# A change to a kernel

A Trainium2 kernel in Tile for eight cores. Each change is traced through the code before it is run; then its result is given, and at the end why.

## The inputs

From the reference program:

~~~python
kernel_name = 'mk_sandwich_d1_jaxref_r4_ea11cb'
~~~

The reference program's inputs, by name, type and shape, before any split over the cores:

~~~text
L0_attn_x: bfloat16 [4, 2048, 256]
L0_attn_weight_qkv: bfloat16 [256, 768]
L0_attn_out_w: bfloat16 [256, 256]
L0_attn_out_b: bfloat16 [256]
L0_ffn_W_r: bfloat16 [256, 256]
L0_ffn_W_k: bfloat16 [256, 256]
L0_ffn_W_v: bfloat16 [256, 256]
L0_ffn_mu_r: bfloat16 [256]
L0_ffn_mu_k: bfloat16 [256]
~~~

## The kernel

This version passes the check below.

~~~python
import numpy as np
import concourse.bass as bass
from concourse import mybir
from concourse.libnrt import PhysicalAddress, get_dma_mask_from_physical, logical_to_physical_core_id
F32 = mybir.dt.float32
BF16 = mybir.dt.bfloat16
I32 = mybir.dt.int32
ACT = mybir.ActivationFunctionType
ALU = mybir.AluOpType
AX = mybir.AxisListType
PE, DVE, POOL, ACTE = (mybir.EngineType.PE, mybir.EngineType.DVE, mybir.EngineType.Pool, mybir.EngineType.Activation)
def input_shard_spec():
    return {"L0_attn_x": (("core_a", "core_b"), "hbm", None)}
def route(arm, target):
    base = arm.logical - arm.logical % 8
    odd = arm.node_id_4 & 1
    src = logical_to_physical_core_id(arm.logical, odd, trn_type="TRN2")
    dst = logical_to_physical_core_id(base + target, odd, trn_type="TRN2")
    return PhysicalAddress.from_phys(dst).pnc, arm.pa.rid, get_dma_mask_from_physical(src, dst)
def engines(mask):
    return bin(mask).count("1")
def kernel(tc, ins, outs):
    nc = tc.nc
    x = ins["L0_attn_x"]
    out = outs[0]
    EPS = 1e-5
    BLOCKS = [(4, 5), (6, 7), (0, 1), (2, 3)]
    S_LIMIT = 28.0
    XN_NORM = 16.1
    GUARD = (S_LIMIT / XN_NORM) ** 2
    with (
        tc.sbuf_pool(name="sb", bufs=1) as sb,
        tc.sbuf_pool(name="wk", bufs=3) as wk,
        tc.sbuf_pool(name="pp", bufs=4) as pp,
        tc.psum_pool(name="ps", bufs=2) as ps,
    ):
        xk_o = sb.tile([128, 2, 8, 128], BF16, name="xk_o")
        xk_p = sb.tile([128, 2, 8, 128], BF16, name="xk_p")
        v_o = sb.tile([128, 8, 258], BF16, name="v_o")
        v_p = sb.tile([128, 8, 258], BF16, name="v_p")
        bnd = sb.tile([128, 256], BF16, name="bnd")
        recv = sb.tile([128, 8, 8, 256], BF16, name="recv")
        x_sb = sb.tile([128, 8, 256], BF16, name="x_sb")
        xr = x[0].rearrange("(p j) c -> p j c", j=8)
        nc.sync.dma_start(out=x_sb[:, 4:8, :], in_=xr[:, 4:8, :])
        nc.sync.dma_start(out=x_sb[:, 0:4, :], in_=xr[:, 0:4, :])
        wqkv = sb.tile([128, 2, 768], BF16, name="wqkv")
        wqkv_d = ins["L0_attn_weight_qkv"].rearrange("(a p) d -> p a d", p=128)
        nc.scalar.dma_start(out=wqkv[:, :, 0:512], in_=wqkv_d[:, :, 0:512])
        nc.scalar.dma_start(out=wqkv[:, :, 512:768], in_=wqkv_d[:, :, 512:768])
        wo = sb.tile([128, 2, 256], BF16, name="wo")
        nc.scalar.dma_start(out=wo[:], in_=ins["L0_attn_out_w"].rearrange("(a p) d -> p a d", p=128))
        nc.vector.memset(bnd[0:1, :], 0.0)
        ident = sb.tile([128, 128], BF16, name="ident")
        nc.gpsimd.memset(ident[:], 0.0)
        nc.gpsimd.affine_select(out=ident[:], in_=ident[:], compare_op=ALU.not_equal, fill=1.0, base=0,
                                pattern=[[-1, 128]], channel_multiplier=1)
        drop = sb.tile([128, 2, 256], BF16, name="drop")
        nc.vector.memset(drop[:, 0, 128:256], 0.0)
        nc.vector.tensor_copy(out=drop[:, 0, 0:128], in_=ident[:])
        last = sb.tile([128, 128], BF16, name="last")
        nc.vector.tensor_scalar(last[:], ident[:, 127:128].to_broadcast([128, 128]), -1.0, None, ALU.mult)
        nc.vector.tensor_copy(out=drop[:, 1, 0:128], in_=last[:])
        nc.vector.tensor_tensor(out=drop[:, 1, 128:256], in0=last[:], in1=ident[:], op=ALU.add)
        cent = sb.tile([128, 2, 256], BF16, name="cent")
        nc.vector.memset(cent[:], -1.0 / 256.0)
        for a in range(2):
            nc.vector.tensor_scalar(cent[:, a, a * 128:(a + 1) * 128], ident[:], -1.0 / 256.0, None, ALU.add)
        ones = sb.tile([128, 128], BF16, name="ones")
        nc.vector.memset(ones[:], 1.0)
        mhalf = sb.tile([128, 16], F32, name="mhalf")
        nc.gpsimd.memset(mhalf[:], -0.5)
        xn = sb.tile([128, 8, 256], BF16, name="xn")
        nc.gpsimd.memset(xn[:, :, 255:256], 1.0)
        nc.gpsimd.memset(v_o[:, :, 256:257], 1.0)
        nc.gpsimd.memset(v_o[:, :, 257:258], 0.0)
        b_t = sb.tile([128, 2, 128], BF16, name="b_t")
        nc.gpsimd.memset(b_t[:], 0.0)
        with nc.allow_non_contiguous_dma(reason="small vectors, one element per partition"):
            nc.scalar.dma_start(out=b_t[:, :, 127:128], in_=ins["L0_attn_out_b"].rearrange("(a p o) -> p a o", p=128, o=1))
            mu_bf = sb.tile([128, 2, 2], BF16, name="mu_bf")
            nc.sync.dma_start(out=mu_bf[:, 0, :], in_=ins["L0_ffn_mu_r"].rearrange("(a p) -> p a", p=128))
            nc.sync.dma_start(out=mu_bf[:, 1, :], in_=ins["L0_ffn_mu_k"].rearrange("(a p) -> p a", p=128))
        wf = sb.tile([128, 3, 2, 256], BF16, name="wf")
        for i, n in enumerate(("L0_ffn_W_r", "L0_ffn_W_k", "L0_ffn_W_v")):
            nc.sync.dma_start(out=wf[:, i], in_=ins[n].rearrange("(a p) d -> p a d", p=128))
        pid = nc.sync.partition_id()
        mu = sb.tile([128, 2, 2], F32, name="mu")
        nc.gpsimd.tensor_copy(out=mu[:], in_=mu_bf[:])
        cc_ctx = tc.collective(replica_groups=[list(range(8))],
                               shared_outs=[xk_p[:], v_p[:], bnd[0:1, :], recv[:]], sems=7)
        cc = cc_ctx.__enter__()
        s_xk, s_v, s_bnd, *s_out = cc.sems
        def rstd_pow(dst, var, eps, n):
            t = wk.tile([128, 16], F32, name="rs_t")
            nc.gpsimd.tensor_scalar(t[:, :n], var, eps, None, ALU.add)
            nc.gpsimd.tensor_tensor(out=dst, in0=t[:, :n], in1=mhalf[:, :n], op=ALU.pow)
        mv1 = sb.tile([128, 8, 2], F32, name="mv1")
        rs1 = sb.tile([128, 8], F32, name="rs1")
        def ln1(p0, n):
            for p in range(p0, p0 + n):
                st = wk.tile([128, 6], F32, name="st1")
                nc.vector.bn_stats(out=st[:], in_=x_sb[:, p, :])
                nc.vector.bn_aggr(out=mv1[:, p, :], in_=st[:])
            rstd_pow(rs1[:, p0:p0 + n], mv1[:, p0:p0 + n, 1], EPS, n)
            for p in range(p0, p0 + n):
                nc.vector.tensor_scalar(xn[:, p, 0:255], x_sb[:, p, 0:255], mv1[:, p, 0:1], rs1[:, p:p + 1],
                                        ALU.subtract, ALU.mult)
            pt = ps.tile([128, 2, n, 128], BF16, name="xT_ps", tag="m")
            for p in range(n):
                for c in range(2):
                    nc.tensor.transpose(out=pt[:, c, p, :], in_=xn[:, p0 + p, c * 128:(c + 1) * 128], identity=ident[:])
            nc.scalar.copy(out=xk_o[:, :, p0:p0 + n, :], in_=pt[:])
        def weight_T(srcs, rhs):
            pts = []
            for s in srcs:
                pt = ps.tile([128, 2, 256], F32, name="wT_ps", tag="m")
                for k in range(2):
                    for a in range(2):
                        nc.tensor.matmul(pt[:, k, :], lhsT=s[:, a, k * 128:(k + 1) * 128], rhs=rhs[:, a, :],
                                         start=(a == 0), stop=(a == 1))
                pts.append(pt)
            return pts
        def contract_d(i0, i1, extra=None):
            pt = ps.tile([128, 2, 256], F32, name="g_ps", tag="m")
            for a in range(2):
                for d in range(2):
                    nc.tensor.matmul(pt[:, a, :], lhsT=wT[:, i0, d, a * 128:(a + 1) * 128], rhs=wT[:, i1, d, :],
                                     start=(d == 0), stop=(d == 1 and not (extra and a == 1)))
            if extra:
                for e in range(2):
                    nc.tensor.matmul(pt[:, 1, :], lhsT=b_t[:, e, :], rhs=cent[:, e, :], start=False, stop=(e == 1))
            return pt
        wT = sb.tile([128, 4, 2, 256], BF16, name="wT")
        G = sb.tile([128, 2, 256], BF16, name="G")
        Wvo = sb.tile([128, 2, 256], BF16, name="Wvo")
        QgT = sb.tile([128, 2, 8, 128], BF16, name="QgT")
        def qg(p0, n):
            for c2 in range(2):
                qp = ps.tile([128, n, 128], F32, name="q_ps", tag="m")
                for c1 in range(2):
                    nc.tensor.matmul(qp[:], lhsT=G[:, c1, c2 * 128:(c2 + 1) * 128], rhs=xk_o[:, c1, p0:p0 + n, :],
                                     start=(c1 == 0), stop=(c1 == 1))
                nc.scalar.copy(out=QgT[:, c2, p0:p0 + n, :], in_=qp[:])
        def vproj(p0):
            vp = ps.tile([128, 2, 256], F32, name="v_ps", tag="m")
            for p in range(2):
                for c in range(2):
                    nc.tensor.matmul(vp[:, p, :], lhsT=xk_o[:, c, p0 + p, :], rhs=Wvo[:, c, :],
                                     start=(c == 0), stop=(c == 1))
            nc.scalar.copy(out=v_o[:, p0:p0 + 2, 0:256], in_=vp[:])
        ln1(4, 2)
        for i, pt in enumerate(weight_T([wqkv[:, :, 0:256], wqkv[:, :, 256:512]], drop)):
            nc.scalar.copy(out=wT[:, i], in_=pt[:])
        g_ps = contract_d(0, 1)
        nc.scalar.activation(out=G[:], in_=g_ps[:], func=ACT.Copy, scale=1.0 / 16.0)
        ln1(6, 2)
        qg(4, 2)
        ln1(0, 4)
        (pt,) = weight_T([wqkv[:, :, 512:768]], drop)
        nc.scalar.copy(out=wT[:, 2], in_=pt[:])
        (pt,) = weight_T([wo], cent)
        nc.scalar.copy(out=wT[:, 3], in_=pt[:])
        vo_ps = contract_d(2, 3, extra=True)
        nc.scalar.copy(out=Wvo[:], in_=vo_ps[:])
        for arm in tc.SwitchCoreId([POOL], n=512):
            pnc, rid, mask = route(arm, arm.logical % 8 ^ 1)
            cc.remote_dma(xk_p[:], xk_o[:], remote_sem=s_xk, pid=pnc, routing_id=rid, dma_engine_mask=mask)
            cc.wait_inc(s_xk, engines(mask), acquire=[xk_p[:]])
        for p in range(0, 8, 2):
            vproj(p)
        for arm in tc.SwitchCoreId([POOL], n=512):
            pnc, rid, mask = route(arm, arm.logical % 8 ^ 1)
            cc.remote_dma(v_p[:], v_o[:], remote_sem=s_v, pid=pnc, routing_id=rid, dma_engine_mask=mask)
            cc.wait_inc(s_v, engines(mask), acquire=[v_p[:]])
        for p in (6, 0, 2):
            qg(p, 2)
        wfT = sb.tile([128, 3, 2, 256], BF16, name="wfT")
        for i0, n in ((0, 2), (2, 1)):
            pt = ps.tile([128, n, 2, 256], BF16, name="wfT_ps", tag="m")
            for i in range(n):
                for a in range(2):
                    for k in range(2):
                        nc.tensor.transpose(out=pt[:, i, k, a * 128:(a + 1) * 128],
                                            in_=wf[:, i0 + i, a, k * 128:(k + 1) * 128], identity=ident[:])
            nc.scalar.copy(out=wfT[:, i0:i0 + n], in_=pt[:])
        x1 = sb.tile([128, 8, 256], BF16, name="x1")
        xn1T = sb.tile([128, 2, 9, 128], BF16, name="xn1T")
        y_sb = sb.tile([128, 8, 256], BF16, name="y_sb")
        def attention(q0):
            acc = [ps.tile([128, 257], F32, name=f"acc{i}", tag=f"acc{i}") for i in range(2)]
            pts = {}
            def qk(kk):
                s = ps.tile([128, 2, 256], F32, name="s_ps", tag="s")
                keys = xk_o if kk < 4 else xk_p
                for i in range(2):
                    for c in range(2):
                        nc.tensor.matmul(s[:, i, :], lhsT=keys[:, c, 2 * (kk % 4) + i, :], rhs=QgT[:, c, q0:q0 + 2, :],
                                         start=(c == 0), stop=(c == 1))
                pt = pp.tile([128, 2, 256], BF16, name="pT")
                nc.scalar.activation(out=pt[:], in_=s[:], func=ACT.Exp)
                pts[kk] = pt
            def pv(kk):
                pt = pts.pop(kk)
                vals = v_o if kk < 4 else v_p
                for i in range(2):
                    for t in range(2):
                        nc.tensor.matmul(acc[t][:], lhsT=pt[:, i, t * 128:(t + 1) * 128],
                                         rhs=vals[:, 2 * (kk % 4) + i, 0:257],
                                         start=(kk == 0 and i == 0), stop=(kk == 7 and i == 1))
            qk(0)
            for kk in range(1, 8):
                qk(kk)
                pv(kk - 1)
            pv(7)
            return acc
        def post(q0, acc):
            mv = wk.tile([128, 2, 2], F32, name="mv2")
            v2 = wk.tile([128, 2], F32, name="v2")
            l_sb = wk.tile([128, 2], F32, name="l_sb")
            for t in range(2):
                st = wk.tile([128, 6], F32, name="st2")
                nc.vector.bn_stats(out=st[:], in_=acc[t][:, 0:256])
                nc.vector.bn_aggr(out=mv[:, t, :], in_=st[:])
                nc.vector.tensor_copy(out=l_sb[:, t:t + 1], in_=acc[t][:, 256:257])
            nc.vector.tensor_tensor(out=l_sb[:], in0=l_sb[:], in1=l_sb[:], op=ALU.mult)
            nc.vector.scalar_tensor_tensor(out=v2[:], in0=l_sb[:], scalar=EPS, in1=mv[:, :, 1], op0=ALU.mult, op1=ALU.add)
            rs = wk.tile([128, 2], F32, name="rs2")
            nc.gpsimd.tensor_tensor(out=rs[:], in0=v2[:], in1=mhalf[:, 0:2], op=ALU.pow)
            mv3 = wk.tile([128, 2, 2], F32, name="mv3")
            xn1 = wk.tile([128, 2, 256], BF16, name="xn1")
            for t in range(2):
                j = q0 + t
                nc.vector.scalar_tensor_tensor(out=x1[:, j, :], in0=acc[t][:, 0:256], scalar=rs[:, t:t + 1],
                                               in1=x_sb[:, j, :], op0=ALU.mult, op1=ALU.add)
                st = wk.tile([128, 6], F32, name="st3")
                nc.vector.bn_stats(out=st[:], in_=x1[:, j, :])
                nc.vector.bn_aggr(out=mv3[:, t, :], in_=st[:])
            rs3 = wk.tile([128, 2], F32, name="rs3")
            rstd_pow(rs3[:], mv3[:, :, 1], EPS, 2)
            j0 = q0
            pt = ps.tile([128, 2, 2, 128], BF16, name="x1T_ps", tag="m")
            for t in range(2):
                j = q0 + t
                nc.vector.tensor_scalar(xn1[:, t, :], x1[:, j, :], mv3[:, t, 0:1], rs3[:, t:t + 1],
                                        ALU.subtract, ALU.mult)
                for c in range(2):
                    nc.tensor.transpose(out=pt[:, c, t, :], in_=xn1[:, t, c * 128:(c + 1) * 128], identity=ident[:])
            nc.scalar.copy(out=xn1T[:, :, j0 + 1:j0 + 3, :], in_=pt[:])
            if j0 == 6:
                nc.scalar.copy(out=xn1T[:, :, 0, 1:128], in_=pt[:, :, 1, 0:127])
            return xn1
        def ffn(j0, n):
            xp = xn1T[:, :, j0:j0 + n, :]
            xc = xn1T[:, :, j0 + 1:j0 + 1 + n, :]
            d = wk.tile([128, 2, 2, 128], BF16, name="ffn_d")
            nc.vector.tensor_tensor(out=d[:, :, :n], in0=xc, in1=xp, op=ALU.subtract)
            mix = wk.tile([128, 2, 2, 2, 128], BF16, name="ffn_mix")
            for m in range(2):
                for c in range(2):
                    nc.vector.scalar_tensor_tensor(out=mix[:, m, c, :n], in0=d[:, c, :n], scalar=mu[:, m, c:c + 1],
                                                   in1=xp[:, c], op0=ALU.mult, op1=ALU.add)
            kp = ps.tile([128, 2, 2, 128], F32, name="k_ps", tag="m")
            for e in range(2):
                for c in range(2):
                    nc.tensor.matmul(kp[:, e, :n, :], lhsT=wfT[:, 1, c, e * 128:(e + 1) * 128], rhs=mix[:, 1, c, :n],
                                     start=(c == 0), stop=(c == 1))
            kr = wk.tile([128, 2, 2, 128], BF16, name="kr")
            nc.scalar.activation(out=kr[:, :, :n], in_=kp[:, :, :n], func=ACT.Relu)
            ka = wk.tile([128, 2, 2, 128], BF16, name="ka")
            nc.vector.tensor_tensor(out=ka[:, :, :n], in0=kr[:, :, :n], in1=kr[:, :, :n], op=ALU.mult)
            rp = ps.tile([128, 2, 256], F32, name="r_ps", tag="m")
            for t in range(n):
                for c in range(2):
                    nc.tensor.matmul(rp[:, t, :], lhsT=mix[:, 0, c, t, :], rhs=wfT[:, 0, c, :],
                                     start=(c == 0), stop=(c == 1))
            th = wk.tile([128, 2, 256], BF16, name="th")
            nc.scalar.activation(out=th[:, :n], in_=rp[:, :n], func=ACT.Tanh, scale=0.5)
            vp = ps.tile([128, 2, 256], F32, name="vv_ps", tag="m")
            for t in range(n):
                for c in range(2):
                    nc.tensor.matmul(vp[:, t, :], lhsT=ka[:, c, t, :], rhs=wfT[:, 2, c, :],
                                     start=(c == 0), stop=(c == 1))
            z = wk.tile([128, 2, 256], BF16, name="z")
            nc.vector.scalar_tensor_tensor(out=z[:, :n], in0=th[:, :n], scalar=1.0, in1=vp[:, :n], op0=ALU.add, op1=ALU.mult)
            mv = wk.tile([128, 2, 2], F32, name="mv4")
            for t in range(n):
                st = wk.tile([128, 6], F32, name="st4")
                nc.vector.bn_stats(out=st[:], in_=z[:, t, :])
                nc.vector.bn_aggr(out=mv[:, t, :], in_=st[:])
            rs = wk.tile([128, 2], F32, name="rs4")
            rstd_pow(rs[:, :n], mv[:, :n, 1], 4 * EPS, n)
            yn = wk.tile([128, 2, 256], BF16, name="yn")
            for t in range(n):
                nc.vector.tensor_scalar(yn[:, t, :], z[:, t, :], mv[:, t, 0:1], rs[:, t:t + 1], ALU.subtract, ALU.mult)
            nc.vector.tensor_tensor(out=y_sb[:, j0:j0 + n], in0=yn[:, :n], in1=x1[:, j0:j0 + n], op=ALU.add)
        of = out.rearrange("b s c -> (b s) c").rearrange("(r p j) c -> p r j c", r=8, p=128, j=8)
        def send(j0, n, sem):
            for arm in tc.SwitchCoreId([POOL], n=512):
                rank = arm.logical % 8
                if rank:
                    pnc, rid, mask = route(arm, 0)
                    cc.remote_dma(recv[:, rank, j0:j0 + n, :], y_sb[:, j0:j0 + n, :], remote_sem=sem, pid=pnc,
                                  routing_id=rid, dma_engine_mask=mask)
                else:
                    total = 0
                    base = arm.logical - rank
                    odd = arm.node_id_4 & 1
                    ph = [logical_to_physical_core_id(base + r, odd, trn_type="TRN2") for r in range(8)]
                    total = sum(engines(get_dma_mask_from_physical(ph[r], ph[0])) for r in range(1, 8))
                    cc.wait_inc(sem, total, acquire=[recv[:, :, j0:j0 + n, :]])
            nc.sync.dma_start(out=of[:, 0, j0:j0 + n, :], in_=y_sb[:, j0:j0 + n, :])
            nc.sync.dma_start(out=of[:, 1:8, j0:j0 + n, :], in_=recv[:, 1:8, j0:j0 + n, :], cond=(pid == 0))
        for q0, _ in BLOCKS:
            acc = attention(q0)
            xn1 = post(q0, acc)
            if q0 == 4:
                ffn(5, 1)
            elif q0 == 6:
                for arm in tc.SwitchCoreId([POOL], n=512):
                    rank = arm.logical % 8
                    if rank % 2 == 0:
                        pnc, rid, mask = route(arm, rank ^ 1)
                        cc.remote_dma(bnd[0:1, :], xn1[127:128, 1, :], remote_sem=s_bnd, pid=pnc, routing_id=rid,
                                      dma_engine_mask=1)
                    else:
                        cc.wait_inc(s_bnd, 1, acquire=[bnd[0:1, :]])
                ffn(6, 2)
                send(5, 3, s_out[0])
            elif q0 == 0:
                bp = ps.tile([128, 2], F32, name="b_ps", tag="m")
                for c in range(2):
                    nc.tensor.matmul(bp[:, c:c + 1], lhsT=bnd[0:1, c * 128:(c + 1) * 128], rhs=ones[0:1, 0:1],
                                     start=True, stop=True)
                nc.scalar.copy(out=xn1T[:, :, 0, 0:1], in_=bp[:].unsqueeze(2))
                ffn(0, 2)
                send(0, 2, s_out[1])
            else:
                ffn(2, 1)
                ffn(3, 2)
                send(2, 3, s_out[2])
        cc_ctx.__exit__(None, None, None)
~~~

## The check

Each version is built for the chip and then run in the instruction-level simulator with its race detector on. The run must end, and the outputs must be finite and agree with the reference within bounds. A version can fail by a data race, a semaphore race, a deadlock, NaN or inf, wrong values, a read of memory that it has not written, or a refusal by the build. The simulator fills memory that was never written with NaN and refuses most reads of bytes that still belong to an earlier tile. Tile gives a tile its slot at its first write; tiles of one tag take their slots in the order in which the code first writes them, while other ready work may be reordered; a deadlock over slots is found when the kernel is built.

## Change 1, to the kernel above

~~~diff
--- before.py
+++ after.py
@@ -24,7 +24,7 @@
     x = ins["L0_attn_x"]
     out = outs[0]
     EPS = 1e-5
-    BLOCKS = [(4, 5), (6, 7), (0, 1), (2, 3)]
+    BLOCKS = [(4, 2), (6, 2), (0, 2), (2, 1), (3, 1)]
     S_LIMIT = 28.0
     XN_NORM = 16.1
     GUARD = (S_LIMIT / XN_NORM) ** 2
@@ -50,24 +50,28 @@
         nc.scalar.dma_start(out=wqkv[:, :, 512:768], in_=wqkv_d[:, :, 512:768])
         wo = sb.tile([128, 2, 256], BF16, name="wo")
         nc.scalar.dma_start(out=wo[:], in_=ins["L0_attn_out_w"].rearrange("(a p) d -> p a d", p=128))
-        nc.vector.memset(bnd[0:1, :], 0.0)
+        warm = sb.tile([128, 512], BF16, name="warm")
+        nc.vector.memset(warm[:], 0.0)
         ident = sb.tile([128, 128], BF16, name="ident")
-        nc.gpsimd.memset(ident[:], 0.0)
-        nc.gpsimd.affine_select(out=ident[:], in_=ident[:], compare_op=ALU.not_equal, fill=1.0, base=0,
-                                pattern=[[-1, 128]], channel_multiplier=1)
+        nc.vector.memset(ident[:], 0.0)
         drop = sb.tile([128, 2, 256], BF16, name="drop")
-        nc.vector.memset(drop[:, 0, 128:256], 0.0)
-        nc.vector.tensor_copy(out=drop[:, 0, 0:128], in_=ident[:])
-        last = sb.tile([128, 128], BF16, name="last")
-        nc.vector.tensor_scalar(last[:], ident[:, 127:128].to_broadcast([128, 128]), -1.0, None, ALU.mult)
-        nc.vector.tensor_copy(out=drop[:, 1, 0:128], in_=last[:])
-        nc.vector.tensor_tensor(out=drop[:, 1, 128:256], in0=last[:], in1=ident[:], op=ALU.add)
+        nc.vector.memset(drop[:], 0.0)
         cent = sb.tile([128, 2, 256], BF16, name="cent")
         nc.vector.memset(cent[:], -1.0 / 256.0)
-        for a in range(2):
-            nc.vector.tensor_scalar(cent[:, a, a * 128:(a + 1) * 128], ident[:], -1.0 / 256.0, None, ALU.add)
+        nc.vector.memset(bnd[0:1, :], 0.0)
         ones = sb.tile([128, 128], BF16, name="ones")
         nc.vector.memset(ones[:], 1.0)
+        def diagonal(ap, n, fill):
+            nc.gpsimd.affine_select(out=ap, in_=ap, compare_op=ALU.not_equal, fill=fill, base=0,
+                                    pattern=[[-1, n]], channel_multiplier=1)
+        diagonal(drop[:, 0, 0:128], 128, 1.0)
+        diagonal(drop[:, 1, 128:255], 127, 1.0)
+        nc.gpsimd.affine_select(out=drop[:, 1, 0:255], in_=drop[:, 1, 0:255], compare_op=ALU.not_equal, fill=-1.0,
+                                base=-127, pattern=[[0, 255]], channel_multiplier=1)
+        diagonal(ident[:], 128, 1.0)
+        wps = ps.tile([128, 512], F32, name="warm_ps", tag="m")
+        for _ in range(9):
+            nc.tensor.matmul(wps[:], lhsT=warm[:, 0:128], rhs=warm[:], start=True, stop=True)
         mhalf = sb.tile([128, 16], F32, name="mhalf")
         nc.gpsimd.memset(mhalf[:], -0.5)
         xn = sb.tile([128, 8, 256], BF16, name="xn")
@@ -76,6 +80,8 @@
         nc.gpsimd.memset(v_o[:, :, 257:258], 0.0)
         b_t = sb.tile([128, 2, 128], BF16, name="b_t")
         nc.gpsimd.memset(b_t[:], 0.0)
+        for a in range(2):
+            diagonal(cent[:, a, a * 128:(a + 1) * 128], 128, 255.0 / 256.0)
         with nc.allow_non_contiguous_dma(reason="small vectors, one element per partition"):
             nc.scalar.dma_start(out=b_t[:, :, 127:128], in_=ins["L0_attn_out_b"].rearrange("(a p o) -> p a o", p=128, o=1))
             mu_bf = sb.tile([128, 2, 2], BF16, name="mu_bf")
@@ -86,15 +92,12 @@
             nc.sync.dma_start(out=wf[:, i], in_=ins[n].rearrange("(a p) d -> p a d", p=128))
         pid = nc.sync.partition_id()
         mu = sb.tile([128, 2, 2], F32, name="mu")
-        nc.gpsimd.tensor_copy(out=mu[:], in_=mu_bf[:])
         cc_ctx = tc.collective(replica_groups=[list(range(8))],
                                shared_outs=[xk_p[:], v_p[:], bnd[0:1, :], recv[:]], sems=7)
         cc = cc_ctx.__enter__()
         s_xk, s_v, s_bnd, *s_out = cc.sems
         def rstd_pow(dst, var, eps, n):
-            t = wk.tile([128, 16], F32, name="rs_t")
-            nc.gpsimd.tensor_scalar(t[:, :n], var, eps, None, ALU.add)
-            nc.gpsimd.tensor_tensor(out=dst, in0=t[:, :n], in1=mhalf[:, :n], op=ALU.pow)
+            nc.gpsimd.tensor_scalar(dst, var, eps, -0.5, ALU.add, ALU.pow)
         mv1 = sb.tile([128, 8, 2], F32, name="mv1")
         rs1 = sb.tile([128, 8], F32, name="rs1")
         def ln1(p0, n):
@@ -148,7 +151,7 @@
                 for c in range(2):
                     nc.tensor.matmul(vp[:, p, :], lhsT=xk_o[:, c, p0 + p, :], rhs=Wvo[:, c, :],
                                      start=(c == 0), stop=(c == 1))
-            nc.scalar.copy(out=v_o[:, p0:p0 + 2, 0:256], in_=vp[:])
+            nc.vector.tensor_copy(out=v_o[:, p0:p0 + 2, 0:256], in_=vp[:])
         ln1(4, 2)
         for i, pt in enumerate(weight_T([wqkv[:, :, 0:256], wqkv[:, :, 256:512]], drop)):
             nc.scalar.copy(out=wT[:, i], in_=pt[:])
@@ -175,6 +178,9 @@
             cc.wait_inc(s_v, engines(mask), acquire=[v_p[:]])
         for p in (6, 0, 2):
             qg(p, 2)
+        nc.gpsimd.tensor_copy(out=mu[:], in_=mu_bf[:])
+        nu = sb.tile([128, 2, 2], F32, name="nu")
+        nc.gpsimd.tensor_scalar(nu[:], mu[:], -1.0, 1.0, ALU.mult, ALU.add)
         wfT = sb.tile([128, 3, 2, 256], BF16, name="wfT")
         for i0, n in ((0, 2), (2, 1)):
             pt = ps.tile([128, n, 2, 256], BF16, name="wfT_ps", tag="m")
@@ -183,53 +189,62 @@
                     for k in range(2):
                         nc.tensor.transpose(out=pt[:, i, k, a * 128:(a + 1) * 128],
                                             in_=wf[:, i0 + i, a, k * 128:(k + 1) * 128], identity=ident[:])
-            nc.scalar.copy(out=wfT[:, i0:i0 + n], in_=pt[:])
+            nc.vector.tensor_copy(out=wfT[:, i0:i0 + n], in_=pt[:])
+        wmix = sb.tile([128, 2, 2, 2, 256], BF16, name="wmix")
+        for m in range(2):
+            for c in range(2):
+                nc.gpsimd.tensor_scalar(wmix[:, m, 0, c, :], wfT[:, m, c, :], mu[:, m, c:c + 1], None, ALU.mult)
+                nc.gpsimd.tensor_scalar(wmix[:, m, 1, c, :], wfT[:, m, c, :], nu[:, m, c:c + 1], None, ALU.mult)
         x1 = sb.tile([128, 8, 256], BF16, name="x1")
         xn1T = sb.tile([128, 2, 9, 128], BF16, name="xn1T")
         y_sb = sb.tile([128, 8, 256], BF16, name="y_sb")
-        def attention(q0):
-            acc = [ps.tile([128, 257], F32, name=f"acc{i}", tag=f"acc{i}") for i in range(2)]
+        def attention(q0, nq):
+            acc = [ps.tile([128, 257], F32, name=f"acc{i}", tag=f"acc{i}") for i in range(nq)]
             pts = {}
+            kn = 4 // nq
+            steps = 16 // kn
+            def side(k, own, other):
+                return (own if k < 8 else other), k % 8
             def qk(kk):
-                s = ps.tile([128, 2, 256], F32, name="s_ps", tag="s")
-                keys = xk_o if kk < 4 else xk_p
-                for i in range(2):
+                s = ps.tile([128, kn, nq * 128], F32, name="s_ps", tag="s")
+                for i in range(kn):
+                    keys, k = side(kk * kn + i, xk_o, xk_p)
                     for c in range(2):
-                        nc.tensor.matmul(s[:, i, :], lhsT=keys[:, c, 2 * (kk % 4) + i, :], rhs=QgT[:, c, q0:q0 + 2, :],
+                        nc.tensor.matmul(s[:, i, :], lhsT=keys[:, c, k, :], rhs=QgT[:, c, q0:q0 + nq, :],
                                          start=(c == 0), stop=(c == 1))
-                pt = pp.tile([128, 2, 256], BF16, name="pT")
+                pt = pp.tile([128, kn, nq * 128], BF16, name="pT")
                 nc.scalar.activation(out=pt[:], in_=s[:], func=ACT.Exp)
                 pts[kk] = pt
             def pv(kk):
                 pt = pts.pop(kk)
-                vals = v_o if kk < 4 else v_p
-                for i in range(2):
-                    for t in range(2):
-                        nc.tensor.matmul(acc[t][:], lhsT=pt[:, i, t * 128:(t + 1) * 128],
-                                         rhs=vals[:, 2 * (kk % 4) + i, 0:257],
-                                         start=(kk == 0 and i == 0), stop=(kk == 7 and i == 1))
+                for i in range(kn):
+                    vals, k = side(kk * kn + i, v_o, v_p)
+                    for t in range(nq):
+                        nc.tensor.matmul(acc[t][:], lhsT=pt[:, i, t * 128:(t + 1) * 128], rhs=vals[:, k, 0:257],
+                                         start=(kk == 0 and i == 0), stop=(kk == steps - 1 and i == kn - 1))
             qk(0)
-            for kk in range(1, 8):
+            for kk in range(1, steps):
                 qk(kk)
                 pv(kk - 1)
-            pv(7)
+            pv(steps - 1)
             return acc
-        def post(q0, acc):
+        def post(q0, nq, acc):
             mv = wk.tile([128, 2, 2], F32, name="mv2")
             v2 = wk.tile([128, 2], F32, name="v2")
             l_sb = wk.tile([128, 2], F32, name="l_sb")
-            for t in range(2):
+            for t in range(nq):
                 st = wk.tile([128, 6], F32, name="st2")
                 nc.vector.bn_stats(out=st[:], in_=acc[t][:, 0:256])
+                nc.vector.tensor_copy(out=l_sb[:, t:t + 1], in_=acc[t][:, 256:257])
                 nc.vector.bn_aggr(out=mv[:, t, :], in_=st[:])
-                nc.vector.tensor_copy(out=l_sb[:, t:t + 1], in_=acc[t][:, 256:257])
-            nc.vector.tensor_tensor(out=l_sb[:], in0=l_sb[:], in1=l_sb[:], op=ALU.mult)
-            nc.vector.scalar_tensor_tensor(out=v2[:], in0=l_sb[:], scalar=EPS, in1=mv[:, :, 1], op0=ALU.mult, op1=ALU.add)
+            nc.vector.tensor_tensor(out=l_sb[:, :nq], in0=l_sb[:, :nq], in1=l_sb[:, :nq], op=ALU.mult)
+            nc.vector.scalar_tensor_tensor(out=v2[:, :nq], in0=l_sb[:, :nq], scalar=EPS, in1=mv[:, :nq, 1],
+                                           op0=ALU.mult, op1=ALU.add)
             rs = wk.tile([128, 2], F32, name="rs2")
-            nc.gpsimd.tensor_tensor(out=rs[:], in0=v2[:], in1=mhalf[:, 0:2], op=ALU.pow)
+            rstd_pow(rs[:, :nq], v2[:, :nq], 0.0, nq)
             mv3 = wk.tile([128, 2, 2], F32, name="mv3")
             xn1 = wk.tile([128, 2, 256], BF16, name="xn1")
-            for t in range(2):
+            for t in range(nq):
                 j = q0 + t
                 nc.vector.scalar_tensor_tensor(out=x1[:, j, :], in0=acc[t][:, 0:256], scalar=rs[:, t:t + 1],
                                                in1=x_sb[:, j, :], op0=ALU.mult, op1=ALU.add)
@@ -237,43 +252,52 @@
                 nc.vector.bn_stats(out=st[:], in_=x1[:, j, :])
                 nc.vector.bn_aggr(out=mv3[:, t, :], in_=st[:])
             rs3 = wk.tile([128, 2], F32, name="rs3")
-            rstd_pow(rs3[:], mv3[:, :, 1], EPS, 2)
-            j0 = q0
-            pt = ps.tile([128, 2, 2, 128], BF16, name="x1T_ps", tag="m")
-            for t in range(2):
+            rstd_pow(rs3[:, :nq], mv3[:, :nq, 1], EPS, nq)
+            pt = ps.tile([128, 2, nq, 128], BF16, name="x1T_ps", tag="m")
+            for t in range(nq):
                 j = q0 + t
                 nc.vector.tensor_scalar(xn1[:, t, :], x1[:, j, :], mv3[:, t, 0:1], rs3[:, t:t + 1],
                                         ALU.subtract, ALU.mult)
                 for c in range(2):
                     nc.tensor.transpose(out=pt[:, c, t, :], in_=xn1[:, t, c * 128:(c + 1) * 128], identity=ident[:])
-            nc.scalar.copy(out=xn1T[:, :, j0 + 1:j0 + 3, :], in_=pt[:])
-            if j0 == 6:
-                nc.scalar.copy(out=xn1T[:, :, 0, 1:128], in_=pt[:, :, 1, 0:127])
+            nc.scalar.copy(out=xn1T[:, :, q0 + 1:q0 + 1 + nq, :], in_=pt[:])
+            if q0 + nq == 8:
+                nc.scalar.copy(out=xn1T[:, :, 0, 1:128], in_=pt[:, :, nq - 1, 0:127])
             return xn1
-        def ffn(j0, n):
+        def ffn(j0, n, fold=False):
             xp = xn1T[:, :, j0:j0 + n, :]
             xc = xn1T[:, :, j0 + 1:j0 + 1 + n, :]
-            d = wk.tile([128, 2, 2, 128], BF16, name="ffn_d")
-            nc.vector.tensor_tensor(out=d[:, :, :n], in0=xc, in1=xp, op=ALU.subtract)
-            mix = wk.tile([128, 2, 2, 2, 128], BF16, name="ffn_mix")
-            for m in range(2):
-                for c in range(2):
-                    nc.vector.scalar_tensor_tensor(out=mix[:, m, c, :n], in0=d[:, c, :n], scalar=mu[:, m, c:c + 1],
-                                                   in1=xp[:, c], op0=ALU.mult, op1=ALU.add)
+            if fold:
+                srcs = [(xc, 0), (xp, 1)]
+                def k_terms(e):
+                    return [(wmix[:, 1, w, c, e * 128:(e + 1) * 128], a[:, c]) for a, w in srcs[::-1] for c in range(2)]
+                def r_terms(t):
+                    return [(a[:, c, t, :], wmix[:, 0, w, c, :]) for a, w in srcs[::-1] for c in range(2)]
+            else:
+                d = wk.tile([128, 2, 2, 128], BF16, name="ffn_d")
+                nc.vector.tensor_tensor(out=d[:, :, :n], in0=xc, in1=xp, op=ALU.subtract)
+                mix = wk.tile([128, 2, 2, 2, 128], BF16, name="ffn_mix")
+                for m in (1, 0):
+                    for c in range(2):
+                        nc.vector.scalar_tensor_tensor(out=mix[:, m, c, :n], in0=d[:, c, :n], scalar=mu[:, m, c:c + 1],
+                                                       in1=xp[:, c], op0=ALU.mult, op1=ALU.add)
+                def k_terms(e):
+                    return [(wfT[:, 1, c, e * 128:(e + 1) * 128], mix[:, 1, c, :n]) for c in range(2)]
+                def r_terms(t):
+                    return [(mix[:, 0, c, t, :], wfT[:, 0, c, :]) for c in range(2)]
+            def chain(dst, terms):
+                for i, (l, r) in enumerate(terms):
+                    nc.tensor.matmul(dst, lhsT=l, rhs=r, start=(i == 0), stop=(i == len(terms) - 1))
             kp = ps.tile([128, 2, 2, 128], F32, name="k_ps", tag="m")
             for e in range(2):
-                for c in range(2):
-                    nc.tensor.matmul(kp[:, e, :n, :], lhsT=wfT[:, 1, c, e * 128:(e + 1) * 128], rhs=mix[:, 1, c, :n],
-                                     start=(c == 0), stop=(c == 1))
+                chain(kp[:, e, :n, :], k_terms(e))
             kr = wk.tile([128, 2, 2, 128], BF16, name="kr")
             nc.scalar.activation(out=kr[:, :, :n], in_=kp[:, :, :n], func=ACT.Relu)
             ka = wk.tile([128, 2, 2, 128], BF16, name="ka")
             nc.vector.tensor_tensor(out=ka[:, :, :n], in0=kr[:, :, :n], in1=kr[:, :, :n], op=ALU.mult)
             rp = ps.tile([128, 2, 256], F32, name="r_ps", tag="m")
             for t in range(n):
-                for c in range(2):
-                    nc.tensor.matmul(rp[:, t, :], lhsT=mix[:, 0, c, t, :], rhs=wfT[:, 0, c, :],
-                                     start=(c == 0), stop=(c == 1))
+                chain(rp[:, t, :], r_terms(t))
             th = wk.tile([128, 2, 256], BF16, name="th")
             nc.scalar.activation(out=th[:, :n], in_=rp[:, :n], func=ACT.Tanh, scale=0.5)
             vp = ps.tile([128, 2, 256], F32, name="vv_ps", tag="m")
@@ -311,9 +335,9 @@
                     cc.wait_inc(sem, total, acquire=[recv[:, :, j0:j0 + n, :]])
             nc.sync.dma_start(out=of[:, 0, j0:j0 + n, :], in_=y_sb[:, j0:j0 + n, :])
             nc.sync.dma_start(out=of[:, 1:8, j0:j0 + n, :], in_=recv[:, 1:8, j0:j0 + n, :], cond=(pid == 0))
-        for q0, _ in BLOCKS:
-            acc = attention(q0)
-            xn1 = post(q0, acc)
+        for q0, nq in BLOCKS:
+            acc = attention(q0, nq)
+            xn1 = post(q0, nq, acc)
             if q0 == 4:
                 ffn(5, 1)
             elif q0 == 6:
@@ -335,8 +359,10 @@
                 nc.scalar.copy(out=xn1T[:, :, 0, 0:1], in_=bp[:].unsqueeze(2))
                 ffn(0, 2)
                 send(0, 2, s_out[1])
+            elif q0 == 2:
+                ffn(2, 1)
+                send(2, 1, s_out[2])
             else:
-                ffn(2, 1)
-                ffn(3, 2)
-                send(2, 3, s_out[2])
+                ffn(3, 2, fold=True)
+                send(3, 2, s_out[3])
         cc_ctx.__exit__(None, None, None)
~~~

### Trace

1. The hunks, in diff order.
- `BLOCKS` becomes (4,2), (6,2), (0,2), (2,1), (3,1); the second number is now a query count.
- Constants: `warm` added; `ident`, `drop` and `cent` rebuilt with memsets and `affine_select`; `last` removed; `bnd` memset moved; nine warm-up matmuls into a PSUM tile of tag `m`.
- `cent` diagonals placed after the `b_t` memset.
- `mu` copy moved below the v exchange; `nu` and `wmix` added.
- `rstd_pow` becomes one GpSimd instruction, without `rs_t`.
- `vproj` and `wfT` evacuations move from `nc.scalar` to `nc.vector`.
- `attention`, `post` take `nq`; `s_ps` and `pT` become [128, kn, nq*128].
- `ffn` gains `fold`, reading `wmix`.
- Final sends split: `send(2, 1, s_out[2])` and `send(3, 2, s_out[3])`.

2. `drop`. The old content was: half 0 = identity then zeros; half 1, row 127 = -1 in columns 0..254 and 0 in column 255, rows p < 127 = 1 at column 128+p. New code zeroes all, then `diagonal(drop[:, 0, 0:128], 128, 1.0)` sets p == i. `diagonal(drop[:, 1, 128:255], 127, 1.0)` sets i = 0..126, so row 127 gets nothing. The third select has base -127 and pattern step 0, hence p-127 is zero only on row 127, where columns 0..254 become -1. Column 255 stays 0. The matrices are equal, element for element.

3. `cent`. Old diagonal: 1 - 1/256 = 255/256; off-diagonal -1/256. New: memset to -1/256, fill 255/256 at `cent[:, a, a*128:(a+1)*128]`. 255 needs eight significant bits, which bf16 holds. The first reader, `weight_T([wo], cent)`, comes later in code, as do `contract_d(..., extra=True)` reads. `ident` has its memset on VectorE and its diagonal on GpSimd; Tile supplies that edge, before `ln1`'s first transpose.

4. Warm-up PSUM. Pool `ps` has tags `m`, `s`, `acc0`, `acc1`, two slots each: 8 banks of 2 KiB, the full 16 KiB per partition, before and after. `wps` is 512 F32 = 2048 bytes, one bank under tag `m`. Does its unread result hold a slot for ever? Its accessors are only the nine matmuls on initialised `warm`, and Tile releases after the last accessor. `ln1(4, 2)` then takes the other slot, and `weight_T`'s two live tiles still fit two slots, their frees being the `wT` copies that need no third tile. No circular wait forms. Later matmuls into the bank start their own groups with `start=True`, so leftover written-bits do not enter sums.

5. `rstd_pow`: `nc.gpsimd.tensor_scalar(dst, var, eps, -0.5, ALU.add, ALU.pow)` gives (var+eps)^-0.5, as the two old instructions did. Is an operand in PSUM? `mv1`, `v2`, `mv3` and `mv` are all SBUF tiles written by VectorE. For `rs2`, eps is 0.0 because `v2` already holds variance + EPS*l². Slices match: `rs3[:, :nq]` with `mv3[:, :nq, 1]`, both [128, nq]. The pow operation itself was already used on GpSimd in tensor form; the Trainium skill does not say whether the immediate form is barred. The printed lines show no conflict.

6. Evacuations by VectorE. `vp` F32 PSUM goes to bf16 `v_o`, and bf16 `wfT_ps` to `wfT`. The Trainium skill's PSUM page lets VectorE read PSUM at any dtype aligned to its element size; both destinations are SBUF. The remote DMA of `v_o[:]` follows the copies through Tile's dependency on `v_o`; columns 256 and 257 come from earlier memsets.

7. `mu`, `nu`, `wmix`. First reader of `mu` is `nu`, then `wmix`, then `ffn(5,1)`: all after the moved copy. `wfT[:, i, k, :]` has input channel k*128+p on partitions, and `mu[:, m, c]` has channel c*128+p, so the per-partition scalar is on the contracted channel. m = 0 is r and `wfT[:,0]` is W_r; m = 1 is k and `wfT[:,1]` is W_k. GpSimd reads `wfT`, SBUF. All 8 slices of `wmix` are written. SBUF growth is 1 KiB for `warm`, 4 KiB for `wmix` and small change, against `recv`'s 32 KiB and modest others; far under the limit.

8. `attention`, nq = 2: kn = 2, steps = 8. Trip kk = 0 uses keys 0, 1 of own; kk = 4 gives k = 8, 9, so peer 0, 1; kk = 7 peer 6, 7. This equals the old indexing. nq = 1: kn = 4, steps = 4. kk = 0 own 0..3, kk = 1 own 4..7, kk = 2 peer 0..3, kk = 3 peer 4..7. `s_ps` is 4*128 F32 = 2048 bytes. Do the four groups in one bank clear one another? Each finishes its two matmuls before the next `start=True`; clearing touches bits, not data, as the PSUM page states. `acc[0]` starts at kk = 0, i = 0 and stops at kk = 3, i = 3, inside one open group in its own bank. `pT` stays 1 KiB, and four slots cover two live tiles.

9. `post`, nq = 1: `pt` is [128,2,1,128], copied to `xn1T[:, :, q0+1:q0+2]`. Only `l_sb`, `v2`, `mv3` slices `:nq` are written and read, so unwritten column 1 is not touched. `q0 + nq == 8` holds only at q0 = 6, with `pt[:, :, 1, 0:127]`. `xn1[127:128, 1, :]` is sent in that block, where t = 1 exists.

10. `ffn` order of availability. `ffn(2,1)` reads slots 2 and 3, written by blocks 0 and 2. `ffn(3,2)` reads slots 3..4 as xp and 4..5 as xc; slot 4 comes from block 3, slot 5 from block 4. All are written first. Fold: xp + mu(xc-xp) = mu*xc + (1-mu)*xp, and `srcs = [(xc, 0), (xp, 1)]` pairs w = 0 with mu and w = 1 with `nu`. k shapes: lhsT [128,128], rhs `a[:, c]` [128,2,128], dst `kp[:, e, :2, :]`. r shapes: lhsT [128,128], rhs [128,256]. Each chain has four matmuls, one start, one stop, done sequentially. Extra rounding of `wmix` to bf16 replaces the rounding of `mix`; similar size. The non-fold reversal `for m in (1, 0)` changes order only.

11. Sends. `sems=7` minus three named leaves four in `s_out`, so index 3 exists. Columns sent: 5..7, 0..1, 2, 3..4: each once. Each semaphore has one wait on core 0, total over senders 1..7, and one increment set. Could core 0's GpSimd wait on `s_out[2]` hang block 3? Senders need pair exchanges and, on odd cores, the boundary row; core 0 issues its own before that wait. The cycle is absent.

12. `bnd` memset still precedes the collective's entry. Even cores never receive it and read zeros; odd cores have `cc.wait_inc(s_bnd, 1, acquire=...)`.

13. Weighing: no race, unwritten byte, or slot cycle was found. The riskiest new access is the folded `ffn(3, 2)` reading `xn1T` slot 4 and `wmix`, closed by `xn1T[:, :, q0 + 1:q0 + 1 + nq, :]` at q0 = 3 and the four-trip `wmix` loop. The remaining doubts are the immediate pow on GpSimd and bf16 rounding of the folded weights. A pass is expected.

Verdict before the run: it passes the check (chance of passing: 87 in 100).

### Result

The version was refused by the build.

~~~text
AssertionError: tensor_scalar on nc.gpsimd: op0=add and op1=pow must each be one of bypass, add, subtract, mult, max, min, is_equal, is_gt, is_ge, is_le, is_lt, the Pool engine's TENSOR_SCALAR op set (neuron-cc: NCC_IXCG966 "Instruction engine check failed (Pool)"; a bit-vector op pair is a Vector-engine-only form there, NCC_IBIR766). not_equal and the bit-vector ops run on nc.vector.tensor_scalar; divide, pow, mod and abs_max on neither engine's tensor_scalar
~~~

## Trying a fix

The build refuses a `tensor_scalar` on `nc.gpsimd` whose `op0` is add and whose `op1` is pow. Each must come from the printed Pool set, which holds add but not pow, and the message bars pow from the Vector engine's `tensor_scalar` too. Change 1 set it off in `rstd_pow`: `nc.gpsimd.tensor_scalar(dst, var, eps, -0.5, ALU.add, ALU.pow)`. Step 5 weighed this form and let it stand. `ln1(4, 2)` reaches it first; `post` (twice) and `ffn` call the same helper. The other `nc.gpsimd.tensor_scalar` calls, for `nu` and `wmix`, use only mult and add. A repair has to raise to -0.5 in an accepted form: the former `tensor_tensor` with `mhalf`, which is still filled. Mending the helper serves every caller, the `rs2` one included; moving engines would not.

~~~diff
--- before.py
+++ after.py
@@ -98,5 +98,7 @@
         s_xk, s_v, s_bnd, *s_out = cc.sems
         def rstd_pow(dst, var, eps, n):
-            nc.gpsimd.tensor_scalar(dst, var, eps, -0.5, ALU.add, ALU.pow)
+            t = wk.tile([128, 16], F32, name="rs_t")
+            nc.gpsimd.tensor_scalar(t[:, :n], var, eps, None, ALU.add)
+            nc.gpsimd.tensor_tensor(out=dst, in0=t[:, :n], in1=mhalf[:, :n], op=ALU.pow)
         mv1 = sb.tile([128, 8, 2], F32, name="mv1")
         rs1 = sb.tile([128, 8], F32, name="rs1")
~~~

Both instructions passed in the first version, and n is at most 4 against the 16 columns of `rs_t` and `mhalf`. The three `rs_t` slots add 192 bytes per partition, and each tile dies at its pow, so no slot cycle arises. Adding 0.0 for `rs2` changes nothing. The refusal came before any simulation, so a second fault could still show: the step-0 `affine_select`, the fifth `xn1` reusing the slot that was sent, or bf16 rounding of `wmix`. None looks wrong; a pass is likely. Chance of passing: 86 in 100.

The patched version passed the check.

The run confirms that the split form builds and that the step-0 `affine_select`, the reused `xn1` slot and the bf16 `wmix` hide no second fault the check can see; the patched version was not run on a chip. The patch cures the fault. It gives up only the one-instruction `rstd_pow`, and for `rs2` it leaves, now as an instruction of its own, an addition of 0.0 that the first kernel did not have. The rest of change 1 stays.

## Why change 1 failed

An op is accepted per instruction and per engine: each op of a GpSimd `tensor_scalar` has to be in that instruction's set, whatever another instruction takes. The rule comes from the message. Before the change, `rstd_pow` kept the power in a `tensor_tensor` that read -0.5 from `mhalf`, and `post` did the same for its first power, so `tensor_scalar` carried the addition alone.

On a chip. The build refuses this version, so no program exists and nothing reaches a chip.

The trace in hindsight. Step 5 went wrong. It took "the pow operation itself was already used on GpSimd in tensor form" as support for the immediate form and closed with "The printed lines show no conflict." That treats an op as legal in one instruction because it is legal in another, and rests on finding no rule against it. The printed kernel gave a sign: it filled `mhalf` with -0.5 and spent a second instruction on the power, although `tensor_scalar` takes a second op and an immediate. Only the op-set rule itself makes this certain. Step 13 kept the immediate pow as a doubt but still forecast a pass.

Step 11 speaks of core 0's "GpSimd" wait and closes on the order in which core 0 issues its sends. By default `cc.wait_inc` executes nothing and holds no engine; later accesses to the `acquire=` buffers wait. Its conclusion stands for that reason, and the patched version ran to its end.

To carry over. For every `tensor_scalar`, one merged from two instructions included, check each op against the set allowed for that instruction on that engine; `pow` being accepted in a GpSimd `tensor_tensor` does not make it legal in `tensor_scalar`.
